# First full version of the fused embedding-gather, three-layer cross-network and top-MLP kernel: five hand-synchronised engine programs

A Trainium2 kernel in raw Bass, reviewed for correctness before it was run.

## The reference

~~~python
import numpy as np
import jax
import jax.numpy as jnp
def _softmax(x, axis=-1):
    return jax.nn.softmax(x, axis=axis)
def _gelu(x):
    return jax.nn.gelu(x, approximate=True)
def _silu(x):
    return jax.nn.silu(x)
def _sigmoid(x):
    return jax.nn.sigmoid(x)
def _layernorm(x, axis=-1, eps=1e-05):
    m = jnp.mean(x, axis=axis, keepdims=True)
    v = jnp.var(x, axis=axis, keepdims=True)
    return (x - m) / jnp.sqrt(v + eps)
def _scatter_add(tgt, idx, src, axis=0):
    return tgt.at[idx].add(src)
def _segment_sum(src, seg, n):
    return jax.ops.segment_sum(src, seg, n)
kernel_name = 'mk_dlrm_tower_d1_rec_r8_613f3c'
def setup_inputs(seed: int=0):
    np.random.seed(seed)
    _w = jnp.asarray
    def _rec_inputs():
        import jax
        import jax.numpy as jnp
        _tk = jax.random.key(seed)
        dense_ctx = jax.random.normal(jax.random.fold_in(_tk, 190), (2048, 16), jnp.float32)
        ids = jnp.stack([jax.random.randint(jax.random.fold_in(_tk, 200 + f), (2048,), 0, v, jnp.int32) for f, v in enumerate([12500, 125000, 1250, 1250, 1000, 1250, 1250, 1000, 12500, 1250, 1250, 1000, 12500, 1000, 1250, 12500, 12500, 125000, 1000, 12500, 1000, 1250, 1000, 125000, 12500, 12500, 1000, 1000, 1250, 1000, 125000, 1000])], axis=1)
        tbl_0 = 0.05 * jax.random.normal(jax.random.fold_in(_tk, 500 + 0), (12500, 16), jnp.float32)
        tbl_1 = 0.05 * jax.random.normal(jax.random.fold_in(_tk, 500 + 1), (125000, 16), jnp.float32)
        tbl_2 = 0.05 * jax.random.normal(jax.random.fold_in(_tk, 500 + 2), (1250, 16), jnp.float32)
        tbl_3 = 0.05 * jax.random.normal(jax.random.fold_in(_tk, 500 + 3), (1250, 16), jnp.float32)
        tbl_4 = 0.05 * jax.random.normal(jax.random.fold_in(_tk, 500 + 4), (1000, 16), jnp.float32)
        tbl_5 = 0.05 * jax.random.normal(jax.random.fold_in(_tk, 500 + 5), (1250, 16), jnp.float32)
        tbl_6 = 0.05 * jax.random.normal(jax.random.fold_in(_tk, 500 + 6), (1250, 16), jnp.float32)
        tbl_7 = 0.05 * jax.random.normal(jax.random.fold_in(_tk, 500 + 7), (1000, 16), jnp.float32)
        tbl_8 = 0.05 * jax.random.normal(jax.random.fold_in(_tk, 500 + 8), (12500, 16), jnp.float32)
        tbl_9 = 0.05 * jax.random.normal(jax.random.fold_in(_tk, 500 + 9), (1250, 16), jnp.float32)
        tbl_10 = 0.05 * jax.random.normal(jax.random.fold_in(_tk, 500 + 10), (1250, 16), jnp.float32)
        tbl_11 = 0.05 * jax.random.normal(jax.random.fold_in(_tk, 500 + 11), (1000, 16), jnp.float32)
        tbl_12 = 0.05 * jax.random.normal(jax.random.fold_in(_tk, 500 + 12), (12500, 16), jnp.float32)
        tbl_13 = 0.05 * jax.random.normal(jax.random.fold_in(_tk, 500 + 13), (1000, 16), jnp.float32)
        tbl_14 = 0.05 * jax.random.normal(jax.random.fold_in(_tk, 500 + 14), (1250, 16), jnp.float32)
        tbl_15 = 0.05 * jax.random.normal(jax.random.fold_in(_tk, 500 + 15), (12500, 16), jnp.float32)
        tbl_16 = 0.05 * jax.random.normal(jax.random.fold_in(_tk, 500 + 16), (12500, 16), jnp.float32)
        tbl_17 = 0.05 * jax.random.normal(jax.random.fold_in(_tk, 500 + 17), (125000, 16), jnp.float32)
        tbl_18 = 0.05 * jax.random.normal(jax.random.fold_in(_tk, 500 + 18), (1000, 16), jnp.float32)
        tbl_19 = 0.05 * jax.random.normal(jax.random.fold_in(_tk, 500 + 19), (12500, 16), jnp.float32)
        tbl_20 = 0.05 * jax.random.normal(jax.random.fold_in(_tk, 500 + 20), (1000, 16), jnp.float32)
        tbl_21 = 0.05 * jax.random.normal(jax.random.fold_in(_tk, 500 + 21), (1250, 16), jnp.float32)
        tbl_22 = 0.05 * jax.random.normal(jax.random.fold_in(_tk, 500 + 22), (1000, 16), jnp.float32)
        tbl_23 = 0.05 * jax.random.normal(jax.random.fold_in(_tk, 500 + 23), (125000, 16), jnp.float32)
        tbl_24 = 0.05 * jax.random.normal(jax.random.fold_in(_tk, 500 + 24), (12500, 16), jnp.float32)
        tbl_25 = 0.05 * jax.random.normal(jax.random.fold_in(_tk, 500 + 25), (12500, 16), jnp.float32)
        tbl_26 = 0.05 * jax.random.normal(jax.random.fold_in(_tk, 500 + 26), (1000, 16), jnp.float32)
        tbl_27 = 0.05 * jax.random.normal(jax.random.fold_in(_tk, 500 + 27), (1000, 16), jnp.float32)
        tbl_28 = 0.05 * jax.random.normal(jax.random.fold_in(_tk, 500 + 28), (1250, 16), jnp.float32)
        tbl_29 = 0.05 * jax.random.normal(jax.random.fold_in(_tk, 500 + 29), (1000, 16), jnp.float32)
        tbl_30 = 0.05 * jax.random.normal(jax.random.fold_in(_tk, 500 + 30), (125000, 16), jnp.float32)
        tbl_31 = 0.05 * jax.random.normal(jax.random.fold_in(_tk, 500 + 31), (1000, 16), jnp.float32)
        _rk = jax.random.fold_in(_tk, 7)
        W_top1 = 0.0693375 * jax.random.normal(jax.random.fold_in(_tk, 801), (208, 512), jnp.float32)
        W_top2 = 0.0441942 * jax.random.normal(jax.random.fold_in(_tk, 802), (512, 256), jnp.float32)
        W_top3 = 0.0625 * jax.random.normal(jax.random.fold_in(_tk, 803), (256, 1), jnp.float32)
        b_top1 = jnp.zeros((512,), jnp.float32)
        b_top2 = jnp.zeros((256,), jnp.float32)
        return (dense_ctx, ids, tbl_0, tbl_1, tbl_2, tbl_3, tbl_4, tbl_5, tbl_6, tbl_7, tbl_8, tbl_9, tbl_10, tbl_11, tbl_12, tbl_13, tbl_14, tbl_15, tbl_16, tbl_17, tbl_18, tbl_19, tbl_20, tbl_21, tbl_22, tbl_23, tbl_24, tbl_25, tbl_26, tbl_27, tbl_28, tbl_29, tbl_30, tbl_31, W_top1, b_top1, W_top2, b_top2, W_top3)
    dense_ctx, ids, tbl_0, tbl_1, tbl_2, tbl_3, tbl_4, tbl_5, tbl_6, tbl_7, tbl_8, tbl_9, tbl_10, tbl_11, tbl_12, tbl_13, tbl_14, tbl_15, tbl_16, tbl_17, tbl_18, tbl_19, tbl_20, tbl_21, tbl_22, tbl_23, tbl_24, tbl_25, tbl_26, tbl_27, tbl_28, tbl_29, tbl_30, tbl_31, W_top1, b_top1, W_top2, b_top2, W_top3 = _rec_inputs()
    def _L0_rec_setup():
        import jax, jax.numpy as jnp
        import numpy as np
        B, M, D = (2048, 32, 16)
        LAYERS = [64, 64, 64]
        key = jax.random.key(seed)
        ks = jax.random.split(key, 4)
        inp = {'embeddings': jax.random.normal(ks[0], (B, M, D), dtype=jnp.float32)}
        hk_1 = M
        for i, hk in enumerate(LAYERS):
            scale = (2.0 / (M * hk_1 + hk)) ** 0.5
            inp[f'W{i}'] = jax.random.normal(ks[i + 1], (M, hk_1, hk), dtype=jnp.float32) * scale
            hk_1 = hk
        return inp
    _L0_rec_all = _L0_rec_setup()
    _L0_rec_in = {k: v for k, v in _L0_rec_all.items() if k in ('W0', 'W1', 'W2')}
    del _L0_rec_all
    return {'dense_ctx': dense_ctx, 'ids': ids, 'tbl_0': tbl_0, 'tbl_1': tbl_1, 'tbl_2': tbl_2, 'tbl_3': tbl_3, 'tbl_4': tbl_4, 'tbl_5': tbl_5, 'tbl_6': tbl_6, 'tbl_7': tbl_7, 'tbl_8': tbl_8, 'tbl_9': tbl_9, 'tbl_10': tbl_10, 'tbl_11': tbl_11, 'tbl_12': tbl_12, 'tbl_13': tbl_13, 'tbl_14': tbl_14, 'tbl_15': tbl_15, 'tbl_16': tbl_16, 'tbl_17': tbl_17, 'tbl_18': tbl_18, 'tbl_19': tbl_19, 'tbl_20': tbl_20, 'tbl_21': tbl_21, 'tbl_22': tbl_22, 'tbl_23': tbl_23, 'tbl_24': tbl_24, 'tbl_25': tbl_25, 'tbl_26': tbl_26, 'tbl_27': tbl_27, 'tbl_28': tbl_28, 'tbl_29': tbl_29, 'tbl_30': tbl_30, 'tbl_31': tbl_31, 'W_top1': W_top1, 'b_top1': b_top1, 'W_top2': W_top2, 'b_top2': b_top2, 'W_top3': W_top3, 'L0_rec_W0': _L0_rec_in['W0'], 'L0_rec_W1': _L0_rec_in['W1'], 'L0_rec_W2': _L0_rec_in['W2']}
def reference(dense_ctx, ids, tbl_0, tbl_1, tbl_2, tbl_3, tbl_4, tbl_5, tbl_6, tbl_7, tbl_8, tbl_9, tbl_10, tbl_11, tbl_12, tbl_13, tbl_14, tbl_15, tbl_16, tbl_17, tbl_18, tbl_19, tbl_20, tbl_21, tbl_22, tbl_23, tbl_24, tbl_25, tbl_26, tbl_27, tbl_28, tbl_29, tbl_30, tbl_31, W_top1, b_top1, W_top2, b_top2, W_top3, L0_rec_W0, L0_rec_W1, L0_rec_W2):
    import jax
    import jax.numpy as jnp
    def _L0_rec_ref(embeddings, W0, W1, W2):
        import jax, jax.numpy as jnp
        import numpy as np
        B, M, D = (2048, 32, 16)
        LAYERS = [64, 64, 64]
        x0 = embeddings
        xk = x0
        outs = []
        for W in (W0, W1, W2):
            xk = jax.nn.relu(jnp.einsum('bmd,bhd,mhk->bkd', x0, xk, W))
            outs.append(jnp.sum(xk, axis=2))
        return jnp.concatenate(outs, axis=1)
    e = jnp.stack([tbl_0[ids[:, 0]], tbl_1[ids[:, 1]], tbl_2[ids[:, 2]], tbl_3[ids[:, 3]], tbl_4[ids[:, 4]], tbl_5[ids[:, 5]], tbl_6[ids[:, 6]], tbl_7[ids[:, 7]], tbl_8[ids[:, 8]], tbl_9[ids[:, 9]], tbl_10[ids[:, 10]], tbl_11[ids[:, 11]], tbl_12[ids[:, 12]], tbl_13[ids[:, 13]], tbl_14[ids[:, 14]], tbl_15[ids[:, 15]], tbl_16[ids[:, 16]], tbl_17[ids[:, 17]], tbl_18[ids[:, 18]], tbl_19[ids[:, 19]], tbl_20[ids[:, 20]], tbl_21[ids[:, 21]], tbl_22[ids[:, 22]], tbl_23[ids[:, 23]], tbl_24[ids[:, 24]], tbl_25[ids[:, 25]], tbl_26[ids[:, 26]], tbl_27[ids[:, 27]], tbl_28[ids[:, 28]], tbl_29[ids[:, 29]], tbl_30[ids[:, 30]], tbl_31[ids[:, 31]]], axis=1)
    z = _L0_rec_ref(e, L0_rec_W0, L0_rec_W1, L0_rec_W2)
    z = z.reshape(z.shape[0], -1)
    h = jnp.concatenate([z, dense_ctx], axis=1)
    h = jnp.maximum(h @ W_top1 + b_top1, 0.0)
    h = jnp.maximum(h @ W_top2 + b_top2, 0.0)
    y = h @ W_top3
    return y
_drawn_inputs = setup_inputs
def setup_inputs(seed=0):
    import zlib
    import numpy as np
    out = dict(_drawn_inputs(seed))
    spreads = {'b_top1': (0.0, 2.0), 'b_top2': (0.0, 0.8)}
    factors = {'tbl_0': 8.0,
     'tbl_1': 8.0,
     'tbl_2': 8.0,
     'tbl_3': 8.0,
     'tbl_4': 8.0,
     'tbl_5': 8.0,
     'tbl_6': 8.0,
     'tbl_7': 8.0,
     'tbl_8': 8.0,
     'tbl_9': 8.0,
     'tbl_10': 8.0,
     'tbl_11': 8.0,
     'tbl_12': 8.0,
     'tbl_13': 8.0,
     'tbl_14': 8.0,
     'tbl_15': 8.0,
     'tbl_16': 8.0,
     'tbl_17': 8.0,
     'tbl_18': 8.0,
     'tbl_19': 8.0,
     'tbl_20': 8.0,
     'tbl_21': 8.0,
     'tbl_22': 8.0,
     'tbl_23': 8.0,
     'tbl_24': 8.0,
     'tbl_25': 8.0,
     'tbl_26': 8.0,
     'tbl_27': 8.0,
     'tbl_28': 8.0,
     'tbl_29': 8.0,
     'tbl_30': 8.0,
     'tbl_31': 8.0,
     'L0_rec_W0': 3.589,
     'L0_rec_W1': 8.0,
     'L0_rec_W2': 8.0,
     'dense_ctx': 7.431}
    for name, (base, spread) in spreads.items():
        noise = np.random.default_rng([zlib.crc32(name.encode()), seed]).standard_normal(out[name].shape)
        drawn = base * np.exp(spread * noise) if base else spread * noise
        out[name] = jnp.asarray(drawn.astype(out[name].dtype))
    for name, factor in factors.items():
        out[name] = (out[name] * factor).astype(out[name].dtype)
    return out
~~~

## The kernel

A first version; none has passed the check yet.

The kernel gathers 32 embedding fields per 128-row block, transposes them and writes them twice to a DRAM scratch so that plain strided loads can produce every operand layout. Layer 0 uses the symmetry of the field pairs to need only five 128-row product tiles. Layers 1 and 2 use sixteen tiles each, with the products shared between VectorE and GpSimd. Layers of neighbouring half-blocks are interleaved over two accumulator banks, and the top MLP runs at the end in the reused `spread` buffer.

~~~python
import concourse.bass as bass
from concourse import mybir
from contextlib import ExitStack
BATCH, FIELDS, DIM, HID = 2048, 32, 16, 64
P = 128
BLOCK = P
BLOCKS = BATCH // BLOCK
BANK = 512
GROUP_D = BANK // BLOCK
GROUPS = DIM // GROUP_D
STEP = 2 * BANK
STEPS_PER_BLOCK = GROUPS // 2
COLS = DIM * BLOCK
FIELD_GROUP = P // DIM
FIELD_GROUPS = FIELDS // FIELD_GROUP
SCRATCH_DMAS = 2
DUP = 2 * FIELDS
DELTAS = [(1, 2), (2, 4), (9, 2), (0, 4), (16, 4)]
SYMMETRIC = 3
T0 = len(DELTAS)
T1 = FIELDS // 2
LOAD = 4
LOADS = T1 // LOAD
POOL_EVERY = 4
POOL_TILES = [j for j in range(T1) if j % POOL_EVERY == POOL_EVERY - 1]
DVE_TILES = [j for j in range(T1) if j % POOL_EVERY != POOL_EVERY - 1]
NV, NP = len(DVE_TILES), len(POOL_TILES)
RING_V, RING_0, RING_P = 6, 2, NP
EARLY = 20
LATE = FIELDS - EARLY
TOP1, TOP2 = 512, 256
Z_COLS = 3 * HID
CHUNK = BANK
def build(nc, dense_t, ids, tables, w0a, w0b, w1, w2, w_top1, b_top1, w_top2, b_top2, w_top3, out):
    F32, I32 = mybir.dt.float32, mybir.dt.int32
    ALU, ACT, AX = mybir.AluOpType, mybir.ActivationFunctionType, mybir.AxisListType
    scratch = nc.dram_tensor("x0_rows", (BLOCKS, DUP, COLS), F32, kind="Internal")
    def x0_rows(block, row, column, pattern):
        return bass.AP(scratch, block * (DUP * COLS) + (row * COLS + column), pattern)
    ctx = ExitStack()
    with ctx:
        def sb(name, shape, dt=F32):
            return ctx.enter_context(nc.sbuf_tensor(name, shape, dt))
        def pb(name, shape, dt=F32):
            return ctx.enter_context(nc.psum_tensor(name, shape, dt))
        def sem(name):
            return ctx.enter_context(nc.semaphore(name))
        ident = sb("ident", [P, P])
        fold = sb("fold", [P, HID])
        w0 = sb("w0", [P, T0, HID])
        w0_mirror = sb("w0_mirror", [P, SYMMETRIC, HID])
        wk = [sb("w1_sb", [P, T1, HID]), sb("w2_sb", [P, T1, HID])]
        wt1 = sb("wt1", [P, 2, TOP1])
        wt2 = sb("wt2", [P, TOP1 // P, TOP2])
        wt3 = sb("wt3", [P, TOP2 // P, 1])
        bt1 = sb("bt1", [P, TOP1 // P])
        bt2 = sb("bt2", [P, TOP2 // P])
        idx_first = sb("idx_first", [P, FIELDS], I32)
        idx_early = sb("idx_early", [P, EARLY], I32)
        idx_late = sb("idx_late", [P, LATE], I32)
        emb = sb("emb", [P, FIELDS, DIM])
        x0t = sb("x0t", [P, FIELD_GROUPS, BLOCK])
        x0_quad = sb("x0_quad", [P, STEP])
        x0_rot = sb("x0_rot", [P, T0, STEP])
        spread = sb("spread", [P, T1, STEP])
        xs = [sb("x1_sb", [P, STEP]), sb("x2_sb", [P, STEP])]
        z0 = sb("z0", [P, RING_0, STEP])
        zv = sb("zv", [P, RING_V, STEP])
        zp = sb("zp", [P, RING_P, STEP])
        act_out = [sb(f"act_out{n}", [P, STEPS_PER_BLOCK * GROUP_D, BLOCK]) for n in range(3)]
        pooled = sb("pooled", [P, 3, BATCH])
        top_z = spread[:, 0:1, :].rearrange("p a (t n) -> p (a t) n", t=2)
        top_h1 = spread[:, 1:3, :].rearrange("p a (t n) -> p (a t) n", t=2)
        top_h2 = spread[:, 3:4, :].rearrange("p a (t n) -> p (a t) n", t=2)
        top_y = spread[0:1, 4:6, :].rearrange("p a n -> p (a n)")
        dense = spread[:, 6:8, :].rearrange("p a n -> p (a n)")
        acc = [pb("acc0", [P, BANK]), pb("acc1", [P, BANK])]
        xp = [pb("x1_ps", [P, STEP]), pb("x2_ps", [P, STEP])]
        pt = pb("pt", [P, FIELD_GROUPS, BLOCK])
        top_ps = pb("top_ps", [P, BANK])
        w_in = sem("w_in")
        idx_first_in, idx_early_in, idx_late_in = sem("idx_first_in"), sem("idx_early_in"), sem("idx_late_in")
        first_gathered, early_gathered, late_gathered = sem("first_gathered"), sem("early_gathered"), sem("late_gathered")
        scratch_written = sem("scratch_written")
        quad_in = sem("quad_in")
        rot_in = [sem(f"rot_in{t}") for t in range(T0)]
        spread_in = [sem(f"spread_in{g}") for g in range(LOADS)]
        dense_in = sem("dense_in")
        out_written = sem("out_written")
        ident_ready, fold_ready, w0_ready = sem("ident_ready"), sem("fold_ready"), sem("w0_ready")
        transposed, x0t_ready = sem("transposed"), sem("x0t_ready")
        spread_ready = sem("spread_ready")
        z0_ready, zv_ready, zp_ready = sem("z0_ready"), sem("zv_ready"), sem("zp_ready")
        z0_used, zv_used, zp_used = sem("z0_used"), sem("zv_used"), sem("zp_used")
        xp_ready = [sem("x1_ps_ready"), sem("x2_ps_ready")]
        xs_ready = [sem("x1_sb_ready"), sem("x2_sb_ready")]
        act_ready = [sem(f"act_ready{n}") for n in range(3)]
        pooled_ready = [sem(f"pooled_ready{n}") for n in range(3)]
        fold_done, top_z_ready = sem("fold_done"), sem("top_z_ready")
        h1_done, h1_ready = sem("h1_done"), sem("h1_ready")
        h2_done, h2_ready = sem("h2_done"), sem("h2_ready")
        y_done, y_ready = sem("y_done"), sem("y_ready")
        LAST = BLOCKS - 1
        block = ctx.enter_context(nc.Block())
        @block.sync
        def _(sp):
            def load_operands0(b, h, step):
                sp.wait_ge(z0_ready, step * T0)
                sp.dma_start(x0_quad[:, :], x0_rows(b, 0, h * STEP, [[COLS, FIELDS], [0, 4], [1, STEP]])
                             ).then_inc(quad_in, 16)
                for t, (first, by) in enumerate(DELTAS):
                    sp.dma_start(x0_rot[:, t, :],
                                 x0_rows(b, first, h * STEP, [[COLS, FIELDS], [by * COLS, 4], [1, STEP]])
                                 ).then_inc(rot_in[t], 16)
            def load_spread(b, h, g):
                for odd in range(2):
                    for ab in range(2):
                        j = LOAD * g + odd
                        q = 64 * odd + 32 * ab
                        sp.dma_start(spread[q:q + 32, j:j + LOAD - 1:2, :],
                                     x0_rows(b, 2 * j + ab, h * STEP,
                                             [[0, 32], [4 * COLS, LOAD // 2], [1, STEP]])
                                     ).then_inc(spread_in[g], 16)
            def write_scratch(b):
                for half in range(2):
                    sp.dma_start(x0_rows(b, half * FIELDS, 0, [[BLOCK, P], [FIELD_GROUP * COLS, FIELD_GROUPS], [1, BLOCK]]),
                                 x0t[:, :, :]).then_inc(scratch_written, 16)
            ids_b = ids.rearrange("(n p) f -> n p f", p=BLOCK)
            sp.dma_start(idx_first[:, :], ids_b[0, :, :]).then_inc(idx_first_in, 16)
            sp.dma_start(idx_early[:, :], ids_b[1, :, 0:EARLY]).then_inc(idx_early_in, 16)
            sp.dma_start(idx_late[:, :], ids_b[1, :, EARLY:FIELDS]).then_inc(idx_late_in, 16)
            for dst, src in ((w0[:, :, :], w0a), (w0_mirror[:, :, :], w0b), (wk[0][:, :, :], w1),
                             (wk[1][:, :, :], w2), (wt1[:, 0, :], w_top1[0:P, :]),
                             (wt1[0:Z_COLS + DIM - P, 1, :], w_top1[P:Z_COLS + DIM, :]),
                             (wt2[:, :, :], w_top2.rearrange("(t p) n -> p t n", p=P)),
                             (wt3[:, 0, :], w_top3[0:P, :]), (wt3[:, 1, :], w_top3[P:2 * P, :]),
                             (bt1[:, :], b_top1), (bt2[:, :], b_top2)):
                sp.dma_start(dst, src).then_inc(w_in, 16)
            sp.wait_ge(x0t_ready, 1)
            write_scratch(0)
            sp.wait_ge(scratch_written, 16 * SCRATCH_DMAS)
            load_operands0(0, 0, 0)
            for g in range(LOADS):
                load_spread(0, 0, g)
            load_operands0(0, 1, 1)
            def half(i, h, last=False, more=True):
                s = 2 * i + h
                nb, nh = (i, 1) if h == 0 else (i + 1, 0)
                if h == 1 and not last:
                    load_operands0(i + 1, 1, 2 * i + 3)
                if not (last and h == 1):
                    for g in range(LOADS):
                        done = LOAD * (g + 1)
                        sp.wait_ge(zv_ready, NV * (2 * s + 1) + sum(j < done for j in DVE_TILES))
                        sp.wait_ge(zp_ready, NP * (2 * s + 1) + sum(j < done for j in POOL_TILES))
                        load_spread(nb, nh, g)
                        if h == 0 and g == 0 and more:
                            sp.wait_ge(early_gathered, 16 * EARLY * (i + 1))
                            sp.dma_start(idx_early[:, :], ids_b[i + 2, :, 0:EARLY]).then_inc(idx_early_in, 16)
                if h == 0 and not last:
                    sp.wait_ge(x0t_ready, i + 2)
                    write_scratch(i + 1)
                    if more:
                        sp.wait_ge(late_gathered, 16 * LATE * (i + 1))
                        sp.dma_start(idx_late[:, :], ids_b[i + 2, :, EARLY:FIELDS]).then_inc(idx_late_in, 16)
                    sp.wait_ge(scratch_written, 16 * SCRATCH_DMAS * (i + 2))
                    load_operands0(i + 1, 0, 2 * i + 2)
            with sp.Fori(0, LAST - 1) as i:
                half(i, 0)
                half(i, 1)
            half(LAST - 1, 0, more=False)
            half(LAST - 1, 1, more=False)
            half(LAST, 0, last=True, more=False)
            sp.wait_ge(zv_ready, NV * 4 * BLOCKS)
            sp.wait_ge(zp_ready, NP * 4 * BLOCKS)
            sp.dma_start(dense[Z_COLS - P:Z_COLS - P + DIM, :], dense_t).then_inc(dense_in, 16)
            for c in range(BATCH // CHUNK):
                sp.wait_ge(y_ready, c + 1)
                sp.dma_start(out[:, c * CHUNK:(c + 1) * CHUNK], top_y[:, c * CHUNK:(c + 1) * CHUNK]
                             ).then_inc(out_written, 16)
            sp.wait_ge(out_written, 16 * (BATCH // CHUNK))
        @block.gpsimd
        def _(pool):
            def gather(f, idx, gathered):
                nc.gpsimd.indirect_dma_start(emb[:, f, :], None, tables[f],
                                             bass.IndirectOffsetOnAxis(ap=idx, axis=0)).then_inc(gathered, 16)
            def early(f):
                gather(f, idx_early[:, f:f + 1], early_gathered)
            def late(f):
                gather(EARLY + f, idx_late[:, f:f + 1], late_gathered)
            def product(layer, run, k):
                nc.gpsimd.tensor_tensor(out=zp[:, k, :], in0=spread[:, POOL_TILES[k], :], in1=xs[layer - 1][:, :],
                                        op=ALU.mult).then_inc(zp_ready, 1)
            nc.gpsimd.memset(ident[:, :], 0.0).then_inc(ident_ready, 1)
            nc.gpsimd.memset(fold[:, :], 0.0).then_inc(fold_ready, 1)
            pool.wait_ge(ident_ready, 1)
            nc.gpsimd.affine_select(out=ident[:, :], in_=ident[:, :], compare_op=ALU.not_equal, fill=1.0, base=0,
                                    pattern=[[-1, P]], channel_multiplier=1).then_inc(ident_ready, 1)
            pool.wait_ge(idx_first_in, 16)
            for f in range(FIELDS):
                gather(f, idx_first[:, f:f + 1], first_gathered)
            for n, base in enumerate((0, -HID)):
                pool.wait_ge(fold_ready, n + 1)
                nc.gpsimd.affine_select(out=fold[:, :], in_=fold[:, :], compare_op=ALU.not_equal, fill=1.0, base=base,
                                        pattern=[[-1, HID]], channel_multiplier=1).then_inc(fold_ready, 1)
            pool.wait_ge(idx_early_in, 16)
            pool.wait_ge(idx_late_in, 16)
            pool.wait_ge(transposed, 1)
            for f in range(EARLY - NP):
                early(f)
            pool.wait_ge(xs_ready[0], 1)
            for k in range(NP):
                pool.wait_ge(spread_ready, POOL_TILES[k] + 1)
                product(1, 0, k)
                early(EARLY - NP + k)
            def half(i, h, last=False, more=True):
                s = 2 * i + h
                if h == 0 and not last:
                    pool.wait_ge(idx_late_in, 16 * (i + 1))
                    for f in range(LATE - NP):
                        late(f)
                if h == 1 and more:
                    for f in range(NP, EARLY - 2 * NP):
                        early(f)
                pool.wait_ge(xs_ready[1], s + 1)
                for k in range(NP):
                    if h == 0 and not last:
                        late(LATE - NP + k)
                    if h == 1 and more:
                        early(EARLY - 2 * NP + k)
                    pool.wait_ge(zp_used, NP * (2 * s) + k + 1)
                    product(2, 2 * s + 1, k)
                if last and h == 1:
                    return
                pool.wait_ge(xs_ready[0], s + 2)
                for k in range(NP):
                    pool.wait_ge(zp_used, NP * (2 * s + 1) + k + 1)
                    pool.wait_ge(spread_ready, T1 * (s + 1) + POOL_TILES[k] + 1)
                    product(1, 2 * s + 2, k)
                    if h == 0 and more:
                        if k == 0:
                            pool.wait_ge(transposed, i + 2)
                            pool.wait_ge(idx_early_in, 16 * (i + 2))
                        early(k)
                    if h == 1 and more:
                        early(EARLY - NP + k)
            with pool.Fori(0, LAST - 1) as i:
                half(i, 0)
                half(i, 1)
            half(LAST - 1, 0, more=False)
            half(LAST - 1, 1, more=False)
            half(LAST, 0, last=True, more=False)
            half(LAST, 1, last=True, more=False)
        @block.vector
        def _(dve):
            dve.wait_ge(w_in, 16 * 11)
            nc.vector.tensor_tensor(out=w0[:, 0:SYMMETRIC, :], in0=w0[:, 0:SYMMETRIC, :], in1=w0_mirror[:, :, :],
                                    op=ALU.add).then_inc(w0_ready, 1)
            def layer0(step, parity):
                dve.wait_ge(quad_in, 16 * (step + 1))
                for t in range(T0):
                    dve.wait_ge(rot_in[t], 16 * (step + 1))
                    if not (isinstance(step, int) and step * T0 + t < RING_0):
                        dve.wait_ge(z0_used, step * T0 + (t + 1 - RING_0))
                    nc.vector.tensor_tensor(out=z0[:, (parity * T0 + t) % RING_0, :], in0=x0_quad[:, :],
                                            in1=x0_rot[:, t, :], op=ALU.mult).then_inc(z0_ready, 1)
            def layer(number, step, run):
                dve.wait_ge(xp_ready[number - 1], step + 1)
                for k, j in enumerate(DVE_TILES):
                    if not (isinstance(run, int) and run * NV + k < RING_V):
                        dve.wait_ge(zv_used, run * NV + (k + 1 - RING_V))
                    if number == 1:
                        dve.wait_ge(spread_ready, step * T1 + (j + 1))
                    nc.vector.tensor_tensor(out=zv[:, k % RING_V, :], in0=xp[number - 1][:, :], in1=spread[:, j, :],
                                            op=ALU.mult).then_inc(zv_ready, 1)
            def pool_dims(n, i):
                dve.wait_ge(act_ready[n], 2 * i + 2)
                nc.vector.tensor_reduce(out=pooled[:, n, bass.ds(i * BLOCK, BLOCK)],
                                        in_=act_out[n][:, :, :].rearrange("p d b -> p b d"),
                                        axis=AX.X, op=ALU.add).then_inc(pooled_ready[n], 1)
            layer0(0, 0)
            layer(1, 0, 0)
            def body(i, last=False):
                layer0(2 * i + 1, 1)
                layer(2, 2 * i, 4 * i + 1)
                layer(1, 2 * i + 1, 4 * i + 2)
                pool_dims(0, i)
                if not last:
                    layer0(2 * i + 2, 0)
                layer(2, 2 * i + 1, 4 * i + 3)
                pool_dims(1, i)
                if not last:
                    layer(1, 2 * i + 2, 4 * i + 4)
                pool_dims(2, i)
            with dve.Fori(0, LAST) as i:
                body(i)
            body(LAST, last=True)
        @block.scalar
        def _(act):
            def copy_x0t(b):
                act.wait_ge(transposed, b + 1)
                if not (isinstance(b, int) and b == 0):
                    act.wait_ge(scratch_written, 16 * SCRATCH_DMAS * b)
                nc.scalar.activation(x0t[:, :, :], pt[:, :, :], ACT.Copy).then_inc(x0t_ready, 1)
            def spread_halves(step, g):
                act.wait_ge(spread_in[g], 64 * (step + 1))
                for j in range(LOAD * g, LOAD * g + LOAD):
                    src, dst = (0, 64) if j % 2 == 0 else (64, 0)
                    nc.scalar.activation(spread[dst:dst + 64, j, :], spread[src:src + 64, j, :], ACT.Copy
                                         ).then_inc(spread_ready, 1)
            def evacuate(n, step, bank, consumed, count, i, h):
                act.wait_ge(consumed, count)
                if n < 2:
                    for ab in range(2):
                        for hh in range(2):
                            for copy in range(2):
                                src, dst = 64 * ab + 32 * hh, 64 * hh + 32 * copy
                                ins = nc.scalar.activation(xp[n][dst:dst + 32, ab * BANK:(ab + 1) * BANK],
                                                           acc[bank][src:src + 32, :], ACT.Relu)
                    ins.then_inc(xp_ready[n], 1)
                act.wait_ge(pooled_ready[n], i)
                nc.scalar.activation(act_out[n][:, h * GROUP_D:(h + 1) * GROUP_D, :],
                                     acc[bank][:, :].rearrange("p (d b) -> p d b", d=GROUP_D),
                                     ACT.Relu).then_inc(act_ready[n], 1)
                if n < 2:
                    act.wait_ge(xp_ready[n], step + 1)
                    nc.scalar.activation(xs[n][:, :], xp[n][:, :], ACT.Copy).then_inc(xs_ready[n], 1)
            copy_x0t(0)
            spread_halves(0, 0)
            evacuate(0, 0, 0, z0_used, T0, 0, 0)
            for g in range(1, LOADS):
                spread_halves(0, g)
            def half(i, h, last=False):
                s = 2 * i + h
                end = last and h == 1
                evacuate(1, s, (1 + 3 * h) % 2, zp_used, NP * (2 * s + 1), i, h)
                if not end:
                    evacuate(0, s + 1, (2 + 3 * h) % 2, z0_used, T0 * (s + 2), i + h, 1 - h)
                    for g in range(LOADS - 1):
                        spread_halves(s + 1, g)
                    if h == 0 and not last:
                        copy_x0t(i + 1)
                evacuate(2, s, (3 + 3 * h) % 2, zp_used, NP * (2 * s + 2), i, h)
                if not end:
                    spread_halves(s + 1, LOADS - 1)
            with act.Fori(0, LAST) as i:
                half(i, 0)
                half(i, 1)
            half(LAST, 0, last=True)
            half(LAST, 1, last=True)
            act.wait_ge(zv_ready, NV * 4 * BLOCKS)
            act.wait_ge(zp_ready, NP * 4 * BLOCKS)
            act.wait_ge(dense_in, 16)
            for c in range(BATCH // CHUNK):
                cs = slice(c * CHUNK, (c + 1) * CHUNK)
                rows = Z_COLS - P
                act.wait_ge(fold_done, c + 1)
                if c > 0:
                    act.wait_ge(h1_done, c * (TOP1 // P))
                nc.scalar.activation(top_z[:, 0, :], acc[0][:, :], ACT.Copy)
                nc.scalar.activation(top_z[0:rows, 1, :], acc[1][0:rows, :], ACT.Copy)
                nc.scalar.activation(top_z[rows:rows + DIM, 1, :], dense[rows:rows + DIM, cs], ACT.Copy
                                     ).then_inc(top_z_ready, 1)
                for t in range(TOP1 // P):
                    act.wait_ge(h1_done, c * (TOP1 // P) + t + 1)
                    if c > 0 and t == 0:
                        act.wait_ge(h2_done, c * (TOP2 // P))
                    nc.scalar.activation(top_h1[:, t, :], xp[t // 2][:, (t % 2) * BANK:(t % 2 + 1) * BANK],
                                         ACT.Relu, bias=bt1[:, t:t + 1]).then_inc(h1_ready, 1)
                for t in range(TOP2 // P):
                    act.wait_ge(h2_done, c * (TOP2 // P) + t + 1)
                    if c > 0 and t == 0:
                        act.wait_ge(y_done, c)
                    nc.scalar.activation(top_h2[:, t, :], [top_ps, pt][t][:, :] if t == 0 else
                                         pt[:, :, :].rearrange("p g b -> p (g b)"),
                                         ACT.Relu, bias=bt2[:, t:t + 1]).then_inc(h2_ready, 1)
                act.wait_ge(y_done, c + 1)
                nc.scalar.activation(top_y[0:1, cs], top_ps[0:1, :], ACT.Copy).then_inc(y_ready, 1)
        @block.tensor
        def _(pe):
            def transpose_block(b):
                by_group = emb[:, :, :].rearrange("p (g m) d -> p g (m d)", g=FIELD_GROUPS)
                if not (isinstance(b, int) and b == 0):
                    pe.wait_ge(early_gathered, 16 * EARLY * b)
                    pe.wait_ge(late_gathered, 16 * LATE * b)
                    pe.wait_ge(x0t_ready, b)
                for g in range(FIELD_GROUPS):
                    ins = nc.tensor.transpose(pt[:, g, :], by_group[:, g, :], ident[:, :])
                ins.then_inc(transposed, 1)
            def contract(bank, weights, z, first, last, used):
                for ab in range(2):
                    ins = nc.tensor.matmul(acc[bank][64 * ab:64 * ab + 64, :], weights,
                                           z[:, ab * BANK:(ab + 1) * BANK], start=first, stop=last)
                ins.then_inc(used, 1)
            def layer0(step, parity, bank):
                for t in range(T0):
                    pe.wait_ge(z0_ready, step * T0 + (t + 1))
                    contract(bank, w0[:, t, :], z0[:, (parity * T0 + t) % RING_0, :], t == 0, t == T0 - 1, z0_used)
            def layer(number, run, bank, between=None):
                k_v = k_p = 0
                for j in range(T1):
                    if j in POOL_TILES:
                        pe.wait_ge(zp_ready, run * NP + (k_p + 1))
                        contract(bank, wk[number - 1][:, j, :], zp[:, k_p, :], j == 0, j == T1 - 1, zp_used)
                        k_p += 1
                    else:
                        pe.wait_ge(zv_ready, run * NV + (k_v + 1))
                        contract(bank, wk[number - 1][:, j, :], zv[:, k_v % RING_V, :], j == 0, j == T1 - 1, zv_used)
                        k_v += 1
                    if j == 1 and between is not None:
                        transpose_block(between)
            pe.wait_ge(ident_ready, 2)
            pe.wait_ge(first_gathered, 16 * FIELDS)
            transpose_block(0)
            pe.wait_ge(w0_ready, 1)
            layer0(0, 0, 0)
            layer(1, 0, 1)
            def half(i, h, last=False):
                s = 2 * i + h
                end = last and h == 1
                if not end:
                    pe.wait_ge(act_ready[2], s)
                    layer0(s + 1, 1 - h, (2 + 3 * h) % 2)
                pe.wait_ge(act_ready[1], s + 1)
                layer(2, 2 * s + 1, (3 + 3 * h) % 2)
                if not end:
                    pe.wait_ge(act_ready[0], s + 2)
                    layer(1, 2 * s + 2, (4 + 3 * h) % 2, i + 1 if h == 0 and not last else None)
            with pe.Fori(0, LAST) as i:
                half(i, 0)
                half(i, 1)
            half(LAST, 0, last=True)
            half(LAST, 1, last=True)
            pe.wait_ge(act_ready[2], 2 * BLOCKS)
            pe.wait_ge(fold_ready, 3)
            for n in range(3):
                pe.wait_ge(pooled_ready[n], BLOCKS)
            rows = Z_COLS + DIM - P
            for c in range(BATCH // CHUNK):
                cs = slice(c * CHUNK, (c + 1) * CHUNK)
                if c > 0:
                    pe.wait_ge(top_z_ready, c)
                nc.tensor.matmul(acc[0][0:HID, :], fold[:, :], pooled[:, 0, cs], start=True, stop=True)
                nc.tensor.matmul(acc[0][HID:P, :], fold[:, :], pooled[:, 1, cs], start=True, stop=True)
                nc.tensor.matmul(acc[1][0:HID, :], fold[:, :], pooled[:, 2, cs], start=True, stop=True
                                 ).then_inc(fold_done, 1)
                pe.wait_ge(top_z_ready, c + 1)
                for t in range(TOP1 // P):
                    if c > 0:
                        pe.wait_ge(h1_ready, (c - 1) * (TOP1 // P) + t + 1)
                    dst = xp[t // 2][:, (t % 2) * BANK:(t % 2 + 1) * BANK]
                    nc.tensor.matmul(dst, wt1[:, 0, t * P:(t + 1) * P], top_z[:, 0, :], start=True, stop=False)
                    nc.tensor.matmul(dst, wt1[0:rows, 1, t * P:(t + 1) * P], top_z[0:rows, 1, :],
                                     start=False, stop=True).then_inc(h1_done, 1)
                if c > 0:
                    pe.wait_ge(y_ready, c)
                for u in range(TOP2 // P):
                    dst = top_ps[:, :] if u == 0 else pt[:, :, :].rearrange("p g b -> p (g b)")
                    for t in range(TOP1 // P):
                        if u == 0:
                            pe.wait_ge(h1_ready, c * (TOP1 // P) + t + 1)
                        ins = nc.tensor.matmul(dst, wt2[:, t, u * P:(u + 1) * P], top_h1[:, t, :],
                                               start=(t == 0), stop=(t == TOP1 // P - 1))
                    ins.then_inc(h2_done, 1)
                for u in range(TOP2 // P):
                    pe.wait_ge(h2_ready, c * (TOP2 // P) + u + 1)
                    ins = nc.tensor.matmul(top_ps[0:1, :], wt3[:, u, :], top_h2[:, u, :],
                                           start=(u == 0), stop=(u == TOP2 // P - 1))
                ins.then_inc(y_done, 1)
def kernel(**inputs):
    import numpy as np
    import concourse.bacc as bacc
    from concourse.bass_utils import run_bass_kernel_spmd
    def plain(name):
        return np.ascontiguousarray(inputs[name])
    W0 = plain("L0_rec_W0")
    m = np.arange(FIELDS)[:, None, None]
    delta = np.array([[first + by * i for first, by in DELTAS] for i in range(4)])[None, :, :]
    other = (m + delta) % FIELDS
    arrays = {"dense_t": np.ascontiguousarray(plain("dense_ctx").T), "ids": plain("ids")}
    for f in range(FIELDS):
        arrays[f"tbl_{f}"] = plain(f"tbl_{f}")
    arrays["w0a"] = np.ascontiguousarray(W0[m, other].reshape(P, T0, HID))
    arrays["w0b"] = np.ascontiguousarray(W0[other, m][:, :, :SYMMETRIC].reshape(P, SYMMETRIC, HID))
    for n in (1, 2):
        w = plain(f"L0_rec_W{n}").reshape(T1, 2, 2, 32, HID)
        arrays[f"w{n}"] = np.ascontiguousarray(w.transpose(2, 1, 3, 0, 4).reshape(P, T1, HID))
    arrays["w_top1"] = plain("W_top1")
    arrays["b_top1"] = np.ascontiguousarray(plain("b_top1").reshape(TOP1 // P, P).T)
    arrays["w_top2"] = plain("W_top2")
    arrays["b_top2"] = np.ascontiguousarray(plain("b_top2").reshape(TOP2 // P, P).T)
    arrays["w_top3"] = plain("W_top3")
    nc = bacc.Bacc("TRN2", target_bir_lowering=False, num_devices=1)
    aps = {name: nc.dram_tensor(name, a.shape, mybir.dt.from_np(a.dtype), kind="ExternalInput").ap()
           for name, a in arrays.items()}
    out = nc.dram_tensor("out", (1, BATCH), mybir.dt.float32, kind="ExternalOutput").ap()
    build(nc, aps["dense_t"], aps["ids"], [aps[f"tbl_{f}"] for f in range(FIELDS)], aps["w0a"], aps["w0b"],
          aps["w1"], aps["w2"], aps["w_top1"], aps["b_top1"], aps["w_top2"], aps["b_top2"], aps["w_top3"], out)
    r = run_bass_kernel_spmd(nc, [arrays], core_ids=[0])
    return r.results[0]["out"].reshape(BATCH, 1)
~~~

## The check

The check is the build for the chip, then a run in the instruction-level simulator with its race detector on. The run must end, and the outputs must be finite and agree with the reference within bounds. The ways it can end:

A. it passes
B. a data race: two accesses to the same memory (SBUF, PSUM or DRAM) that nothing orders, a PSUM bank conflict among them
C. a semaphore race: a wait that different increments can meet, or an increment or clear that is not ordered with a wait and can change what the wait sees
D. deadlock or hang: instructions wait on each other for ever, whether the build finds the cycle, the simulator stops, or the run times out
E. NaN or inf turns up in an output or on the way
F. wrong values: finite, but they differ from the reference by more than the check allows
G. a read of memory that was never written or still holds another tile's data, or an access out of bounds
H. the build refuses the kernel: no space, an operand or instruction that the hardware rules do not allow, or a check of the builder such as low-precision accumulation
I. the chip stops the program with an error

## The review, before the run

**Algebra and layout: safe.** `DELTAS` gives offsets 1,3,5,7 / 2,6,10,14 / 9,11,13,15, whose mirrors are folded in through `w0_mirror`. The multiples of 4 complete all 32. The highest scratch row read is 16+31+12=59, under 64. `xp` partition 64·hh+32·copy+r matches `w.transpose(2, 1, 3, 0, 4)`. `fold` adds partitions k and 64+k. The top row split 128+64+16 matches `wt1`.

**Space.** SBUF comes to about 207.9 kB per partition, against roughly 213 kB usable. PSUM is 2+4+1+1 = 8 banks. Both fit, SBUF narrowly.

**Accumulator banks.** In time order they are L0(0):0, L1(0):1, L0(1):0, L2(0):1, L1(1):0, L0(2):1, L2(1):0. The waits `act_ready[2], s`, `act_ready[1], s + 1` and `act_ready[0], s + 2` each cover the previous user.
- The exception is L0(1), whose wait is for 0. It is covered because PE has passed `zp_ready`, which follows `xs_ready[0]`, which ScalarE raises after its last read of `acc[0]`.
- The two `ab` groups lie in different quadrants, so their start flags do not clear each other (the Trainium skill, PSUM page).

**Rings.**
- `zv`: 12 tiles per run over 6 slots, so `k % RING_V` holds across runs.
- `z0`: 5 tiles over 2 slots, and `parity*T0+t` keeps the parity.
- `zp`: one slot per tile, guarded by the previous run's `zp_used`.

**`spread`.** SP reloads group g only after `NV * (2 * s + 1)` plus the DVE tiles of layer 2, and likewise for Pool. That covers both layers' reads and the earlier ScalarE copy. Each step adds 4×16=64 to `spread_in[g]`, matching the wait.

**Gathers.** Early fields are 4+8+4+4=20 and late fields 8+4=12 per block. The waits on `transposed`, `early_gathered` and `late_gathered` protect `emb` and both index tiles. At `half(14)` the late gathers need 15 transposes, and `half(13, 0)` already waited for 15.

**Scratch and `x0t`.** Two DMAs give 32 per block. SP waits for the total before any load, and ScalarE waits `16 * SCRATCH_DMAS * b` before overwriting `x0t`.

**Deadlock.** The tightest chain is ScalarE in `copy_x0t(i + 1)` ahead of `evacuate(2, s)`. The transpose needs PE at j=1 of L1(s+1). That needs spread group 0 and `act_ready[0]`, both already produced. Pool's wait for `transposed, i + 2` comes after its last late gather, and PE transposes before it needs j=3. SP issues the early ids before waiting on group 1. No cycle was found.

**ScalarE, `xp` and `xs`.** E0(s+1) overwrites `xp[0]` and `xs[0]` after `zp_used` has reached NP(2s+1), so all L1(s) readers are done. The same holds for index 1. ScalarE waits on its own `xp_ready` before reading back.

**Top MLP.** `top_z`, `top_h1`, `top_h2`, `top_ps` and `pt` each have a reverse wait for c>0. Biases reach ScalarE through DVE's `16 * 11` wait and `w0_ready`. Rows 80–127 of the second `top_z` half are never read.

**Numerics.** Everything is fp32, and every read PSUM partition is written.

**Least trust: `nc.scalar.activation(xs[n][:, :], xp[n][:, :], ACT.Copy)`.** VectorE starts reading the same `xp[n]` banks at `xp_ready`. ScalarE reads them later, after the `act_out` pass, and nothing orders the two. In the first step they almost surely overlap, since VectorE is waiting for exactly that increment. Both are reads, so no data hazard exists. The Trainium skill's PSUM page, however, counts ScalarE-read against VectorE-read on one bank and quadrant as a collision. This fails if the detector models that rule, and passes if it needs a write.

**Second doubt.** The quad and rot DMAs pair a 32×4×1024 source with a 128×1024 destination. The element counts agree, but a strict shape check would refuse them.

Chances: A 60%, B 17%, C 2%, D 5%, E 1%, F 4%, G 2%, H 8%, I 1%.

Forecast: A

## The result

The version failed with a data race.

~~~text
PsumBankConflict: PSUM bank conflict (core 0): DVE READ(x1_ps) and the earlier Activation READ(x1_ps) both use PSUM bank 2, partitions 0-31, and nothing orders them: the earlier instruction is Activation instruction #15 and engine DVE is only synchronized with Activation instructions through #13. Two engines may not access one 2048-byte PSUM bank within the same 32-partition quadrant at the same time, reads included and whether or not their bytes overlap (here partitions 0-127 on Activation and 0-127 on DVE): the bank is one single-ported RAM per partition and the hardware does not arbitrate. On trn2 the NEFF runs to completion and NRT reports TRAINIUM_NC_ERROR_TYPE_PSUM_COLLISION (NRT_EXEC_COMPLETED_WITH_ERR, code 1004), a colliding read can return corrupted data and a colliding Activation or DVE write is mostly dropped; measured for every pairing of a PE write, an Activation read or write and a DVE read or write in one block, clean across quadrants and across banks. Order the two with a semaphore wait, or put them on different banks. (neuron-cc's scheduler fences such pairs, in a pass concourse does not run; Tile serializes the accesses to each PSUM bank.)
Prior Instruction I-1596 : ACT Activation wait:S[x1_ps_ready]>=1 out=[dt.float32@x1_sb_set:[[1024, 128], [1, 1024]]] in=[dt.float32@x1_ps_set:[[1024, 128], [1, 1024]], 0, 1, 0] func=ActivationFunctionType.Copy  update:S[x1_sb_ready]++1
Current Instruction I-1062 : DVE TensorTensor wait:S[spread_ready]>=1 out=[dt.float32@zv_set:[[6144, 128], [1, 1024]]] in=[dt.float32@x1_ps_set:[[1024, 128], [1, 1024]], dt.float32@spread_set:[[16384, 128], [1, 1024]]] op=AluOpType.mult  update:S[zv_ready]++1
~~~

## The repair

A later version passed the same check. Against the failing version:

~~~diff
--- before.py
+++ after.py
@@ -21,6 +21,7 @@
 T1 = FIELDS // 2
 LOAD = 4
 LOADS = T1 // LOAD
+assert LOAD == 4
 POOL_EVERY = 4
 POOL_TILES = [j for j in range(T1) if j % POOL_EVERY == POOL_EVERY - 1]
 DVE_TILES = [j for j in range(T1) if j % POOL_EVERY != POOL_EVERY - 1]
@@ -31,6 +32,8 @@
 TOP1, TOP2 = 512, 256
 Z_COLS = 3 * HID
 CHUNK = BANK
+def odd_tiles(j):
+    return (j + 1) // 2
 def build(nc, dense_t, ids, tables, w0a, w0b, w1, w2, w_top1, b_top1, w_top2, b_top2, w_top3, out):
     F32, I32 = mybir.dt.float32, mybir.dt.int32
     ALU, ACT, AX = mybir.AluOpType, mybir.ActivationFunctionType, mybir.AxisListType
@@ -84,7 +87,8 @@
         scratch_written = sem("scratch_written")
         quad_in = sem("quad_in")
         rot_in = [sem(f"rot_in{t}") for t in range(T0)]
-        spread_in = [sem(f"spread_in{g}") for g in range(LOADS)]
+        full_in = [sem(f"full_in{g}") for g in range(LOADS)]
+        half_in = [sem(f"half_in{g}") for g in range(LOADS)]
         dense_in = sem("dense_in")
         out_written = sem("out_written")
         ident_ready, fold_ready, w0_ready = sem("ident_ready"), sem("fold_ready"), sem("w0_ready")
@@ -114,13 +118,13 @@
                                  ).then_inc(rot_in[t], 16)
             def load_spread(b, h, g):
                 for odd in range(2):
-                    for ab in range(2):
+                    rows = HID // 2 if odd else HID
+                    for field in range(2):
                         j = LOAD * g + odd
-                        q = 64 * odd + 32 * ab
-                        sp.dma_start(spread[q:q + 32, j:j + LOAD - 1:2, :],
-                                     x0_rows(b, 2 * j + ab, h * STEP,
-                                             [[0, 32], [4 * COLS, LOAD // 2], [1, STEP]])
-                                     ).then_inc(spread_in[g], 16)
+                        sp.dma_start(spread[HID * field:HID * field + rows, j:j + LOAD - 1:2, :],
+                                     x0_rows(b, 2 * j + field, h * STEP,
+                                             [[0, rows], [4 * COLS, LOAD // 2], [1, STEP]])
+                                     ).then_inc((half_in if odd else full_in)[g], 16)
             def write_scratch(b):
                 for half in range(2):
                     sp.dma_start(x0_rows(b, half * FIELDS, 0, [[BLOCK, P], [FIELD_GROUP * COLS, FIELD_GROUPS], [1, BLOCK]]),
@@ -150,9 +154,7 @@
                     load_operands0(i + 1, 1, 2 * i + 3)
                 if not (last and h == 1):
                     for g in range(LOADS):
-                        done = LOAD * (g + 1)
-                        sp.wait_ge(zv_ready, NV * (2 * s + 1) + sum(j < done for j in DVE_TILES))
-                        sp.wait_ge(zp_ready, NP * (2 * s + 1) + sum(j < done for j in POOL_TILES))
+                        sp.wait_ge(zp_used, NP * (2 * s + 1) + (g + 1))
                         load_spread(nb, nh, g)
                         if h == 0 and g == 0 and more:
                             sp.wait_ge(early_gathered, 16 * EARLY * (i + 1))
@@ -171,8 +173,7 @@
             half(LAST - 1, 0, more=False)
             half(LAST - 1, 1, more=False)
             half(LAST, 0, last=True, more=False)
-            sp.wait_ge(zv_ready, NV * 4 * BLOCKS)
-            sp.wait_ge(zp_ready, NP * 4 * BLOCKS)
+            sp.wait_ge(zp_used, NP * 4 * BLOCKS)
             sp.dma_start(dense[Z_COLS - P:Z_COLS - P + DIM, :], dense_t).then_inc(dense_in, 16)
             for c in range(BATCH // CHUNK):
                 sp.wait_ge(y_ready, c + 1)
@@ -210,24 +211,24 @@
                 early(f)
             pool.wait_ge(xs_ready[0], 1)
             for k in range(NP):
-                pool.wait_ge(spread_ready, POOL_TILES[k] + 1)
+                pool.wait_ge(spread_ready, odd_tiles(POOL_TILES[k]))
                 product(1, 0, k)
                 early(EARLY - NP + k)
             def half(i, h, last=False, more=True):
                 s = 2 * i + h
                 if h == 0 and not last:
-                    pool.wait_ge(idx_late_in, 16 * (i + 1))
                     for f in range(LATE - NP):
                         late(f)
                 if h == 1 and more:
                     for f in range(NP, EARLY - 2 * NP):
                         early(f)
-                pool.wait_ge(xs_ready[1], s + 1)
                 for k in range(NP):
                     if h == 0 and not last:
                         late(LATE - NP + k)
                     if h == 1 and more:
                         early(EARLY - 2 * NP + k)
+                    if k == 0:
+                        pool.wait_ge(xs_ready[1], s + 1)
                     pool.wait_ge(zp_used, NP * (2 * s) + k + 1)
                     product(2, 2 * s + 1, k)
                 if last and h == 1:
@@ -235,12 +236,16 @@
                 pool.wait_ge(xs_ready[0], s + 2)
                 for k in range(NP):
                     pool.wait_ge(zp_used, NP * (2 * s + 1) + k + 1)
-                    pool.wait_ge(spread_ready, T1 * (s + 1) + POOL_TILES[k] + 1)
+                    if h == 0 and more and k == 1:
+                        pool.wait_ge(transposed, i + 2)
+                        pool.wait_ge(idx_early_in, 16 * (i + 2))
+                    if h == 1 and more and k == NP - 1:
+                        pool.wait_ge(idx_late_in, 16 * (i + 2))
+                    pool.wait_ge(spread_ready, T1 // 2 * (s + 1) + odd_tiles(POOL_TILES[k]))
                     product(1, 2 * s + 2, k)
-                    if h == 0 and more:
-                        if k == 0:
-                            pool.wait_ge(transposed, i + 2)
-                            pool.wait_ge(idx_early_in, 16 * (i + 2))
+                    if h == 0 and more and k > 0:
+                        if k == 1:
+                            early(0)
                         early(k)
                     if h == 1 and more:
                         early(EARLY - NP + k)
@@ -269,8 +274,10 @@
                 for k, j in enumerate(DVE_TILES):
                     if not (isinstance(run, int) and run * NV + k < RING_V):
                         dve.wait_ge(zv_used, run * NV + (k + 1 - RING_V))
-                    if number == 1:
-                        dve.wait_ge(spread_ready, step * T1 + (j + 1))
+                    if number == 1 and j % 2:
+                        dve.wait_ge(spread_ready, step * (T1 // 2) + odd_tiles(j))
+                    elif number == 1:
+                        dve.wait_ge(full_in[j // LOAD], 32 * (step + 1))
                     nc.vector.tensor_tensor(out=zv[:, k % RING_V, :], in0=xp[number - 1][:, :], in1=spread[:, j, :],
                                             op=ALU.mult).then_inc(zv_ready, 1)
             def pool_dims(n, i):
@@ -303,28 +310,24 @@
                     act.wait_ge(scratch_written, 16 * SCRATCH_DMAS * b)
                 nc.scalar.activation(x0t[:, :, :], pt[:, :, :], ACT.Copy).then_inc(x0t_ready, 1)
             def spread_halves(step, g):
-                act.wait_ge(spread_in[g], 64 * (step + 1))
-                for j in range(LOAD * g, LOAD * g + LOAD):
-                    src, dst = (0, 64) if j % 2 == 0 else (64, 0)
-                    nc.scalar.activation(spread[dst:dst + 64, j, :], spread[src:src + 64, j, :], ACT.Copy
-                                         ).then_inc(spread_ready, 1)
+                act.wait_ge(half_in[g], 32 * (step + 1))
+                for j in range(LOAD * g + 1, LOAD * g + LOAD, 2):
+                    for q in (0, HID):
+                        ins = nc.scalar.activation(spread[q + 32:q + 64, j, :], spread[q:q + 32, j, :], ACT.Copy)
+                    ins.then_inc(spread_ready, 1)
             def evacuate(n, step, bank, consumed, count, i, h):
                 act.wait_ge(consumed, count)
                 if n < 2:
-                    for ab in range(2):
-                        for hh in range(2):
-                            for copy in range(2):
-                                src, dst = 64 * ab + 32 * hh, 64 * hh + 32 * copy
-                                ins = nc.scalar.activation(xp[n][dst:dst + 32, ab * BANK:(ab + 1) * BANK],
-                                                           acc[bank][src:src + 32, :], ACT.Relu)
-                    ins.then_inc(xp_ready[n], 1)
+                    for operand, ready in ((xp[n], xp_ready[n]), (xs[n], xs_ready[n])):
+                        for ab in range(2):
+                            for dst in (0, HID):
+                                ins = nc.scalar.activation(operand[dst:dst + HID, ab * BANK:(ab + 1) * BANK],
+                                                           acc[bank][HID * ab:HID * ab + HID, :], ACT.Relu)
+                        ins.then_inc(ready, 1)
                 act.wait_ge(pooled_ready[n], i)
                 nc.scalar.activation(act_out[n][:, h * GROUP_D:(h + 1) * GROUP_D, :],
                                      acc[bank][:, :].rearrange("p (d b) -> p d b", d=GROUP_D),
                                      ACT.Relu).then_inc(act_ready[n], 1)
-                if n < 2:
-                    act.wait_ge(xp_ready[n], step + 1)
-                    nc.scalar.activation(xs[n][:, :], xp[n][:, :], ACT.Copy).then_inc(xs_ready[n], 1)
             copy_x0t(0)
             spread_halves(0, 0)
             evacuate(0, 0, 0, z0_used, T0, 0, 0)
@@ -348,8 +351,7 @@
                 half(i, 1)
             half(LAST, 0, last=True)
             half(LAST, 1, last=True)
-            act.wait_ge(zv_ready, NV * 4 * BLOCKS)
-            act.wait_ge(zp_ready, NP * 4 * BLOCKS)
+            act.wait_ge(zp_used, NP * 4 * BLOCKS)
             act.wait_ge(dense_in, 16)
             for c in range(BATCH // CHUNK):
                 cs = slice(c * CHUNK, (c + 1) * CHUNK)
@@ -483,8 +485,8 @@
     arrays["w0a"] = np.ascontiguousarray(W0[m, other].reshape(P, T0, HID))
     arrays["w0b"] = np.ascontiguousarray(W0[other, m][:, :, :SYMMETRIC].reshape(P, SYMMETRIC, HID))
     for n in (1, 2):
-        w = plain(f"L0_rec_W{n}").reshape(T1, 2, 2, 32, HID)
-        arrays[f"w{n}"] = np.ascontiguousarray(w.transpose(2, 1, 3, 0, 4).reshape(P, T1, HID))
+        w = plain(f"L0_rec_W{n}").reshape(T1, P, HID)
+        arrays[f"w{n}"] = np.ascontiguousarray(w.transpose(1, 0, 2))
     arrays["w_top1"] = plain("W_top1")
     arrays["b_top1"] = np.ascontiguousarray(plain("b_top1").reshape(TOP1 // P, P).T)
     arrays["w_top2"] = plain("W_top2")
~~~

## Which parts matter

Each of these was run through the same check:

- only the part of the repair at lines 24 to 34 (from `POOL_EVERY = 4`) of the failing version: failed with a data race, as before
- only the part of the repair at lines 325 to 487 (from `if n < 2:`) of the failing version: deadlocked ("DeadlockException: Deadlock detected! / simulate(): machine quiescent with 49 timeline(s) still parked — deadlock: /   core 0 I-1083: parked on SemWait { wait: SyncWait { sync_type: semaphore, id: 130, ant_name: Some("zv_used"), wait_mode: sem_ge_imm, wait_value: Some(4), wait_reg: None }, receive_overhead_ns: 11 }")
- the repair without its part at lines 174 to 219 (from `sp.wait_ge(zv_ready, NV * 4 * BLOCKS)`) of the failing version: deadlocked ("DeadlockException: Deadlock detected! / simulate(): machine quiescent with 51 timeline(s) still parked — deadlock: /   core 0 I-1080: parked on SemWait { wait: SyncWait { sync_type: semaphore, id: 133, ant_name: Some("z0_used"), wait_mode: sem_ge_reg, wait_value: None, wait_reg: Some("DVE_tmp_1077") }, receive_overhead_ns: 7 }")
- the repair without its part at lines 225 to 243 (from `pool.wait_ge(xs_ready[1], s + 1)`) of the failing version: deadlocked ("DeadlockException: Deadlock detected! / simulate(): machine quiescent with 23 timeline(s) still parked — deadlock: /   core 0 I-1197: parked on SemWait { wait: SyncWait { sync_type: semaphore, id: 134, ant_name: Some("zv_used"), wait_mode: sem_ge_reg, wait_value: None, wait_reg: Some("DVE_tmp_1194") }, receive_overhead_ns: 11 }")
- the repair without its part at lines 325 to 487 (from `if n < 2:`) of the failing version: failed with a data race ("RaceCondition: Single-core race (core 0) / WRITE(x1_sb) without proper synchronization with prior op WRITE(x1_sb) which is Activation instruction #10, but this WRITE is only synchronized with Activation instructions through #9. / Prior Instruction I-1517 : ACT Activation out=[dt.float32@x1_sb_set:[[1024, 64], [1, 512]]] in=[dt.float32@acc0_set:[[512, 64], [1, 512]], 0, 1, 0] func=ActivationFunctionType.Relu ")

## Why

**The fault.** For `n < 2`, `evacuate` makes two operand copies of the layer's activations. It writes `xp[n]` with eight Relus and releases VectorE at once with `ins.then_inc(xp_ready[n], 1)`. It then does the `act_out` pass and only afterwards fills `xs[n]` by reading `xp[n]` back: `nc.scalar.activation(xs[n][:, :], xp[n][:, :], ACT.Copy)`. VectorE's `layer` waits for `xp_ready` and reads the same `xp` tensor as `in0` of every product. In the first step, and in every layer-2 step, no wait orders ScalarE's late read against VectorE's early reads.

**The count.** ScalarE instructions are numbered from the start:
- `copy_x0t(0)` is #1.
- `spread_halves(0, 0)` is #2 to #5.
- The eight Relus are #6 to #13.
- The `act_out` pass is #14.
- The `xs` copy is #15.

`xp_ready` is raised by #13. The first layer-1 product (j=0) also waits for `spread_ready` >= 1, which #2 satisfies. That is the message: the conflict is with #15, and VectorE is synchronised only through #13. `x1_ps` follows the two one-bank accumulators, so it starts at bank 2.

**Extent, by reading (not run).**
- In the first step j=0, 1 and 2 are exposed. j=4 needs `spread_ready` >= 5, which comes after the copy.
- In later layer-1 steps `spread_halves(s + 1, 0)` follows the whole evacuation, so `spread_ready` happens to order the pair.
- Layer 2 has no such wait, so its early products are exposed in every step.

**The cure.** The repair fills both operands straight from the accumulator: `for operand, ready in ((xp[n], xp_ready[n]), (xs[n], xs_ready[n])):`. It also deletes the second `if n < 2:` block with its copy. In the layer loop ScalarE then never reads `xp`; its remaining PSUM reads go to `acc` and `pt`, which VectorE never touches. The unordered shared read is gone, so this is a cure and not a silenced check.

**What the parts show.** Both halves of that change are needed.
- *Only lines 325 to 487* deletes the old copy without the new writes, so nothing increments `xs_ready`. By reading, Pool, before its first product, parks on `pool.wait_ge(xs_ready[0], 1)`. PE in its first layer-1 run parks at j=3 on `zp_ready`. VectorE in its first layer-1 run parks at k=9 on `zv_used` >= 4, with three tiles consumed.
- *The repair without lines 325 to 487* writes `xs` twice. New Relus #6–#9 fill `xp` and #10–#13 fill `xs`. The surviving copy waits only on `xp_ready`, raised by #9, so it races with #10.

**The rest is mainly a layout change, with some waits and gathers changed or moved.** `full_in`/`half_in`, 64-row loads, `odd_tiles` and the plain weight reshape belong together. With this layout both operands cost eight Relus in all.
- The new `spread_halves` raises `spread_ready` 8 times a step instead of 16, so Pool's thresholds must follow.
- *Without lines 174 to 219*, Pool's prologue waits for 12 at k=2 and only 8 arrive. ScalarE's next evacuation, later in its own program, needs all four Pool products first.
- *Without lines 225 to 243*, Pool's first `half` asks for 16+4=20, while steps 0 and 1 give 16 together.
- *Only lines 24 to 34*, the helper and the assert, changes nothing.

These runs do not show that the layout change is needed against the conflict. By reading it is not.

**A smaller repair, not run.** Keep the old layout, write `xs[n]` from `acc[bank]` with a second set of the same eight Relus, raise `xs_ready[n]` on the last one, and drop the copy. The second set must come before the `act_out` pass, because that pass raises `act_ready[n]`, which lets PE reuse the bank. The evidence does not settle its cost, nor whether another fault lay behind the first one in the old layout.

## On a chip

It would do harm on a chip. The Trainium skill's PSUM page reports that a ScalarE read overlapping a VectorE read of one bank and quadrant raised `PSUM_COLLISION` on every measured execute and mostly returned wrong data. The tool's message says that a colliding read can return corrupted data. Here a wrong read would put corrupted activations into `xs` or into VectorE's products.

## The review in hindsight

The review named the cause and chose another letter. It quoted the exact `xs` copy as the place of least trust. It said that "nothing orders the two" and that in the first step "they almost surely overlap". It also cited the rule that counts read against read as a collision.

The step that went wrong is "Both are reads, so no data hazard exists", followed by "passes if it needs a write". That left the verdict to a guess that the detector might ignore two reads, and gave B only 17%. With an unordered pair, a near-certain overlap and a stated collision rule, the code already broke a chip rule, so B should have led.

The review did not carry the search further. Counting ScalarE's instructions to #13 and #15 would have shown the gap exactly. Following layer 2, which has no `spread_ready` wait, would have shown that exposure recurs every step and not only at the start.

The second doubt, the shapes of the quad and rot DMAs, proved unfounded: the failing run got past building them, and the repaired version keeps them and passes.

## What to carry to other kernels

When one engine fills a PSUM tensor and signals a consumer, check whether the producer reads that tensor again after the signal. Two reads by different engines on one bank and quadrant need an order just as a write does. Fill a second copy from the original source before that source is released for reuse, or release the consumer only after the last producer access. When a repair changes how often a semaphore rises per step, move every threshold on it together: by reading, that is why two of the partial repairs here deadlocked.
